# A change to a kernel

A Trainium2 kernel in raw Bass. Each change is traced through the code before it is run; then its result is given, and at the end why.

## The inputs

From the reference program:

~~~python
kernel_name = 'mk_gps_d1_gnn_r32_85af66'
~~~

The reference program's inputs, by name, type and shape:

~~~text
x: float32 [3125, 256]
src: int32 [50000]
dst: int32 [50000]
L0_gnn_W1: float32 [256, 128]
L0_gnn_b1: float32 [128]
L0_gnn_W2: float32 [128, 256]
L0_gnn_b2: float32 [256]
L0_mix_t: float32 [4]
L0_mix_w_qkv: float32 [256, 384]
L0_mix_mem_kv: float32 [2, 4, 32, 4]
L0_mix_w_out: float32 [128, 256]
L0_mix_b_out: float32 [256]
L0_mix_g_out: float32 [256]
L0_mix_g_pre: float32 [256]
L0_ffn_router_w: float32 [8, 256]
L0_ffn_w1: float32 [8, 256, 256]
L0_ffn_b1: float32 [8, 256]
L0_ffn_w2: float32 [8, 256, 256]
L0_ffn_b2: float32 [8, 256]
~~~

## The kernel

This version passes the check below. Parts that the changes do not touch are left out, as marked.

~~~python
from contextlib import ExitStack
import concourse.bass as bass
from concourse import mybir
ALU = mybir.AluOpType
ACT = mybir.ActivationFunctionType
AX = mybir.AxisListType
F32 = mybir.dt.float32
BF16 = mybir.dt.bfloat16
F16 = mybir.dt.float16
F32R = mybir.dt.float32r
I32 = mybir.dt.int32
P = 128
NODES, DIM, HID, EDGES = 3125, 256, 128, 50000
HEADS, HEAD_DIM, MEM = 4, 32, 4
EXPERTS = 8
W = 5
PT = 125
C = 5
SLOTS = C * W
WINDOWS = NODES // W
EDGE_TILES = -(-EDGES // P)
TCH = -(-EDGE_TILES // P)
TLAST = EDGE_TILES - (TCH - 1) * P
STEPS = 1024
CH = STEPS // P
KEYS = SLOTS * W
NO_NODE = 4000
NO_KEY = 1000.0
UNIT = 8
GROUP = 4
GROUPS = P // GROUP
QKV = 3 * HID
assert EDGE_TILES + WINDOWS - 1 <= STEPS and SLOTS * PT == NODES
TILE_GROUPS = [(n, min(4, SLOTS - n)) for n in range(0, SLOTS, 4)]
class Steps:
    def __init__(self, eng, sem):
        self.eng, self.sem, self.n, self.base = eng, sem, 0, 0
    def did(self, ins):
        ins.then_inc(self.sem, 1)
        self.n += 1
    def wait(self):
        self.eng.wait_ge(self.sem, self.base + self.n)
    def enter(self, i, per):
        self.start, self.per, self.base = self.n, per, i * per
    def leave(self, count):
        assert self.n - self.start == self.per, (self.n - self.start, self.per)
        self.n, self.base = self.start + count * self.per, 0
def gps_layer(nc, x, src, dst, gnn_w1, gnn_b1, gnn_w2, gnn_b2, w_qkv, mem_kv, w_out, b_out, g_out,
              g_pre, router_w, moe_w1, moe_b1, moe_w2, moe_b2, out):
    ctx = ExitStack()
    with ctx:
        def sb(name, shape, dt, scope=ctx):
            return scope.enter_context(nc.sbuf_tensor(name, shape, dt))
        def sem(name):
            return ctx.enter_context(nc.semaphore(name))
        psA, psB, psC, psD = (ctx.enter_context(nc.psum_tensor(f"ps{n}", [P, 1024], F32)) for n in "ABCD")
# ... lines 57 to 70 left out
        scale = sb("scale", [P, 2], F32)
# ... lines 72 to 84 left out
        SUMS_BYTES = (2 * CH * W * HID * 2 + W * HID * 4 + W * P * 4)
        COUNTS_BYTES = KEYS * P * 2
        HOT_BYTES = 2 * UNIT * (P + KEYS) * 2
        HS2_BYTES = SLOTS * 2 * HID * 2
        LOOP_BYTES = SUMS_BYTES + HS2_BYTES + 2 * COUNTS_BYTES + HOT_BYTES
        with ExitStack() as st:
            used = 0
            def early(name, shape, dt):
                nonlocal used
                size = {F32: 4, I32: 4, F16: 2, BF16: 2}[dt]
                for n in shape[1:]:
                    size *= n
                used += size
                return sb(name, shape, dt, st)
            def up_to(offset, name):
                nonlocal used
                assert used <= offset, (name, used, offset)
                if used < offset:
                    sb(f"before_{name}", [P, (offset - used) // 2], F16, st)
                used = offset
# ... lines 105 to 144 left out
            outside = early("outside", [P, STEPS], BF16)
            r_in = early("r_in", [P, STEPS], BF16)
            iota_s = early("iota_s", [P, STEPS], F16)
            up_to(SUMS_BYTES + HS2_BYTES, "counts")
            e_dst = early("e_dst", [P, TCH, P], I32)
            e_src = early("e_src", [P, TCH, P], I32)
            dst_w = early("dst_w", [P, TCH, P], I32)
            src_w = early("src_w", [P, TCH, P], I32)
            src_c = early("src_c", [P, TCH, P], I32)
            src_d = early("src_d", [P, TCH, P], F32)
            past = early("past", [P, TCH, STEPS], F16)
            r_hot = early("r_hot", [P, W, STEPS], BF16)
            up_to(SUMS_BYTES + HS2_BYTES + COUNTS_BYTES, "second_counts")
            xn = early("xn", [P, SLOTS, DIM], F32)
            tile_at = early("tile_at", [P, TCH, STEPS], F16)
            up_to(LOOP_BYTES, "qkv")
            qkv = early("qkv", [P, SLOTS, QKV + 1], F32)
            gout_all = early("gout_all", [P, DIM], F32)
            mix = qkv[:, :, HID:QKV]
        with ExitStack() as st:
            part2 = sb("part2", [P, 2, CH, W * HID], F16, st)
            post = sb("post", [P, W * HID], F32, st)
            aggT = sb("aggT", [P, W, P], F32, st)
            experts_from = st.pop_all()
            hs2 = sb("hs2", [P, SLOTS, 2, HID], F16, st)
            counts = sb("counts", [P, 2, P, KEYS], F16, st)
            hot_b = sb("hot_b", [P, 2, 2, P, GROUP], BF16, st)
            hot_k = sb("hot_k", [P, 2, 2, KEYS, GROUP], BF16, st)
            counts5 = counts[:, :, :, :].rearrange("p r s (a d) -> p r a d s", d=W)
        with ExitStack() as st:
            w_hi = sb("w_hi", [P, 2, EXPERTS, 2, DIM], F32R, st)
            with ExitStack() as raw:
                w_raw = sb("w_raw", [P, 2, EXPERTS, 2, DIM], F32, raw)
# ... lines 178 to 242 left out
        acc_mixed = sem("acc_mixed")
        acc_xn_ok = sem("acc_xn_ok")
        hot_ready = sem("hot_ready")
        built = sem("built")
        counts_ok = sem("counts_ok")
        summed = sem("summed")
        sums_high_ok = sem("sums_high_ok")
        sums_low_ok = sem("sums_low_ok")
# ... lines 251 to 280 left out
        hs_low_ok = sem("hs_low_ok")
# ... lines 282 to 287 left out
        second_in = sem("second_in")
        second_ok = sem("second_ok")
        stored = sem("stored")
        block = ctx.enter_context(nc.Block())
        HALVES = ((0, 312, 0), (311, 314, 1))
        assert HALVES[1][0] + HALVES[1][1] == W * PT
        def out_place(f, d):
            bank = (3 * f + d // 2) % 4
            at = 512 * (bank % 2) + DIM * (d % 2)
            return (psC, psD)[bank // 2][0:PT, at:at + DIM]
        TOKEN_PARTS = ((0, 0, W, psA[:, 0:W * P]), (1, 0, 3, psA[:, W * P:8 * P]), (1, 3, W, psC[:, 512:512 + 2 * P]))
# ... lines 299 to 301 left out
        def _(sp):
# ... lines 303 to 337 left out
            for to, frm in loads:
                sp.dma_start(to, frm).then_inc(in_w, 16)
            assert len(loads) == 17
            sp.wait_ge(summed, 2 * CH + 1)
            for i, w, loaded in ((0, moe_w1, in_w1), (1, moe_w2, in_w2)):
                sp.dma_start(w_raw[:, i, :, :, :].rearrange("p e k f -> p (e k) f"), w.rearrange("e (k p) f -> p (e k) f", p=P)).then_inc(loaded, 16)
            out_v = out.rearrange("(c p m) f -> p c (m f)", p=PT, m=W)
            for c in range(C):
                sp.wait_ge(weighted, 4 + 3 * EXPERTS * (c + 1))
                for lo, hi in ((0, 112), (112, PT)):
                    sp.dma_start(out_v[lo:hi, c], acc_v[lo:hi, c]).then_inc(stored, 16)
            sp.wait_ge(stored, 32 * C)
        IN_W = 16 * 17
        IN_EDGES = 16 * 10
# ... lines 352 to 386 left out
        CONSTS = 9
        FIRST = 9
        assert FIRST + P // UNIT == SLOTS
        @block.vector
        def _(v):
# ... lines 392 to 469 left out
            def hot_unit(slot, column):
                cols = bass.ds(column, UNIT)
                for hot, n, val in ((hot_b, P, brow), (hot_k, KEYS, key)):
                    v.tensor_tensor(hot[:, slot], iota_j[:, 0:n, :].unsqueeze(1).to_broadcast([P, 2, n, GROUP]),
                                    val[:, cols].rearrange("p (g s) -> p g s", g=2).unsqueeze(2).to_broadcast([P, 2, n, GROUP]),
                                    ALU.is_equal).then_inc(hot_ready, 1)
            qv = qkv[0:PT, :, 0:HID].rearrange("p n (h d) -> p n h d", h=HEADS)
            qr = qred[0:PT, :].rearrange("p (n h) -> p n h", h=HEADS)
            def q_block(c):
                sl = slice(W * c, W * c + W)
                return qv[:, sl], qr[:, sl], qr[:, sl].unsqueeze(3).to_broadcast([PT, W, HEADS, HEAD_DIM])
            def q_softmax_end(c):
                q, r, rb = q_block(c)
                v.wait_ge(q_exp, c + 1)
                st.did(v.tensor_reduce(r, q, AX.X, ALU.add))
                st.wait()
                st.did(v.reciprocal(r, r))
                st.wait()
                v.tensor_tensor(q, q, rb, ALU.mult).then_inc(q_done, 1)
            def block_done(c):
                q, r, rb = q_block(c)
                v.wait_ge(projected_qkv_ok, W * c + W)
                h = hs[0:PT, W * c:W * c + W, :]
                v.tensor_tensor(h, h, dinv[0:PT, W * c:W * c + W].unsqueeze(2).to_broadcast([PT, W, HID]), ALU.mult).then_inc(hs_ok, 1)
                st.did(v.tensor_reduce(r, q, AX.X, ALU.max))
                st.wait()
                v.tensor_tensor(q, q, rb, ALU.subtract).then_inc(q_sub, 1)
                st.did(v.tensor_reduce(kmax_of[0:PT, c, :], qkv[0:PT, W * c:W * c + W, HID:2 * HID].rearrange("p n f -> p f n"), AX.X, ALU.max))
                v.wait_ge(hs_ok, c + 1)
                st.did(v.tensor_reduce(hs_max[0:PT, c + 1:c + 2], h.rearrange("p d f -> p (d f)"), AX.X, ALU.max, apply_absolute_value=True))
            v.wait_ge(dinv_ok, 1)
            for unit in range(P // UNIT + 2):
                n = FIRST + unit - 2
                v.wait_ge(built, 2 * unit + 2)
                hot_unit(unit % 2, UNIT * unit)
                if n == FIRST + 1:
                    block_done(0)
# ... lines 507 to 544 left out
            def hs_low(c, n):
                v.wait_ge(hs_high_ok, n + 1)
                v.scalar_tensor_tensor(hs2[0:PT, bass.ds(W * c, W), 1, :], hs[0:PT, bass.ds(W * c, W), :], scale[0:PT, 0:1],
                                       hs2[0:PT, bass.ds(W * c, W), 0, :], ALU.mult, ALU.subtract).then_inc(hs_low_ok, 1)
# ... lines 549 to 582 left out
            v.wait_ge(attention_pe, 5)
            v.tensor_copy(wmix[:], psB[:, 256:256 + DIM]).then_inc(attention_dve, 1)
            for g, (n0, tiles) in enumerate(TILE_GROUPS):
                v.wait_ge(attended, g + 1)
# ... lines 587 to 589 left out
            st.did(v.tensor_scalar(small[0:PT, 3, :], small[0:PT, 3, :], 1e-12, 1.0 / DIM ** 0.5, ALU.max, ALU.mult))
            st.wait()
            v.reciprocal(mnorm[0:PT, :], small[0:PT, 3, :]).then_inc(norm_ok, 1)
            v.nop().then_inc(sums_low_ok, 2)
            v.nop().then_inc(merge_used, 1)
            v.nop().then_inc(hs_ok, 1)
            v.nop().then_inc(second_ok, 2)
            v.wait_ge(norm_ok, 1)
            v.wait_ge(projected_h_ok, SLOTS)
            st.wait()
            def hot_units(count, chunk, first, g):
                with v.Fori(0, count) as i:
                    for u in range(2):
                        v.wait_ge(built, 4 * i + 2 * (first + u + 1) + g)
                        hot_unit(u, 2 * UNIT * i + P * chunk + UNIT * (first + u))
            for layer in range(2):
                k0, g0 = CH * layer, GROUPS * (1 + CH * layer)
                def two_chunks(kp, last):
                    for par in range(2):
                        if not (last and par):
                            hot_units(7 if last else 8, 2 * kp + par + 1, 2, 2 * GROUPS * kp + (g0 + GROUPS * par))
                        v.wait_ge(sums_high_ok, 2 * kp + (k0 + par + 1))
                        hi_p, lo_p = (part2[:, part, bass.ds(2 * kp + par, 1), :].rearrange("p a f -> p (a f)") for part in range(2))
                        v.scalar_tensor_tensor(lo_p, (psB, psC)[par][:, 0:W * HID], 1.0 / P, hi_p, ALU.mult, ALU.subtract).then_inc(sums_low_ok, 1)
                with v.Fori(0, CH // 2 - layer) as kp:
                    two_chunks(kp, False)
                if layer:
                    two_chunks(CH // 2 - 1, True)
                post_v = post[0:PT, :].rearrange("p (d f) -> p d f", d=W)
                if layer == 0:
                    for c in range(C):
# ... lines 621 to 639 left out
            def token_low(c):
                v.wait_ge(token_high_ok, c + 1)
                cols = slice(W * PT * c, W * PT * (c + 1))
                v.tensor_tensor(tokT_lo[:, :, cols], tokT[:], tokT_hi[:, :, cols].bitcast(F32), ALU.subtract).then_inc(token_low_ok, 1)
# ... lines 644 to 722 left out
            def add_bias2(g, n0, tiles):
                v.wait_ge(bias2_in, g + 1)
                a = acc[0:PT, bass.ds(n0, tiles), :]
                v.tensor_tensor(a, a, (psC, psD)[g % 2][0:PT, 0:DIM * tiles].rearrange("p (t f) -> p t f", f=DIM), ALU.add).then_inc(bias2_ok, 1)
# ... lines 727 to 730 left out
            def take(base, c, f):
                v.wait_ge(down, base + (f + 3))
                v.wait_ge(weighted, 3 * base + (3 * f + 4))
                for d in range(W):
                    a = acc[0:PT, bass.ds(W * c + d, 1), :].rearrange("p a f -> p (a f)")
                    cw = comb[0:PT, bass.ds(W * c + d, 1), f:f + 1].rearrange("p a e -> p (a e)")
                    y = v.scalar_tensor_tensor(a, out_place(f, d), cw, a, ALU.mult, ALU.add)
                    if d % 2 or d == W - 1:
                        y.then_inc(weighted, 1)
# ... lines 740 to 752 left out
        def _(pe):
# ... lines 754 to 782 left out
            def transposes(n):
                pe.wait_ge(xn_ok, n + 1)
                if n >= 2:
                    pe.wait_ge(xn_transposed_ok, n - 1)
                for k in range(2):
                    m = pe.transpose(psB[:, 512 * (n % 2) + P * k:512 * (n % 2) + P * k + PT], xn[0:PT, n, P * k:P * k + P], ident[0:PT, 0:PT])
                m.then_inc(xn_transposed, 1)
            def project(n):
                if n == 0:
                    pe.wait_ge(wcat_ok, 2)
                pe.wait_ge(xn_transposed_ok, n + 1)
                if n >= 2:
                    pe.wait_ge(projected_h_ok, n - 1)
                    pe.wait_ge(projected_qkv_ok, n - 1)
                for k in range(2):
                    m = pe.matmul(psC[0:PT, 512 * (n % 2):512 * (n % 2) + 512], xnT[:, n % 2, k, :], wcat[:, k, :], start=(k == 0), stop=(k == 1))
                m.then_inc(projected, 1)
            def build(g, j, slot, ps):
                if j % 2 == 0:
                    pe.wait_ge(hot_ready, g + 2)
                bank = 512 * (j % 2)
                for q in range(GROUP):
                    m = pe.matmul(ps[:, bank + KEYS * q:bank + KEYS * q + KEYS], hot_b[:, slot, j % 2, :, q], hot_k[:, slot, j % 2, :, q],
                                  start=True, stop=True)
                m.then_inc(built, 1)
            pe.nop().then_inc(built, 4)
            transposes(0)
            for n in range(SLOTS):
                if n + 1 < SLOTS:
# ... lines 812 to 815 left out
                if n >= FIRST:
                    for j in range(2):
                        g = 2 * (n - FIRST) + j
                        if g >= 4:
                            pe.wait_ge(counts_ok, g - j)
                        build(g, j, (n - FIRST) % 2, (psA, psD)[(n - FIRST) % 2])
            def spread_scale(layer):
                pe.wait_ge(max_ok, layer + 1)
                pe.transpose(psD[0:1, 768:768 + PT], hs_max[0:PT, 0:1], ident[0:PT, 0:PT]).then_inc(max_in, 1)
                pe.wait_ge(pow_ok, layer + 1)
                pe.matmul(psD[:, 896:898], ones_row[:, :], top_hs[:, 2:4], start=True, stop=True).then_inc(pow_in, 1)
            pe.wait_ge(attention_dve, 1)
            pe.wait_ge(counts_ok, GROUPS + 2)
            pe.transpose(psA[:, 0:PT], kmax[0:PT, :], ident[0:PT, 0:PT]).then_inc(attention_pe, 1)
            pe.wait_ge(attention_dve, 3)
            pe.wait_ge(projected_qkv_ok, SLOTS)
            pe.transpose(psB[0:MEM, 0:P], mem_k[:], ident[:, :])
            pe.transpose(psB[0:MEM, 256:256 + P], mem_v[:], ident[:, :])
            pe.matmul(psA[:, 256:256 + P], kmax_mat[:], ident[:, :], start=True, stop=True).then_inc(attention_pe, 1)
            spread_scale(0)
            pe.wait_ge(attention_dve, 9)
# ... lines 837 to 847 left out
            def q_transposes(g):
                if g >= 2:
                    pe.wait_ge(q_transposed_ok, g - 1)
                n0, tiles = TILE_GROUPS[g]
                for t in range(tiles):
                    m = pe.transpose(psD[:, 512 * (g % 2) + PT * t:512 * (g % 2) + PT * t + PT], qkv[0:PT, n0 + t, 0:HID], ident[0:PT, 0:PT])
                m.then_inc(q_transposed, 1)
# ... lines 855 to 867 left out
                for t in range(tiles):
                    m = pe.matmul((psC, psB)[g % 2][0:PT, DIM * t:DIM * t + DIM], qT[:, g % 2, PT * t:PT * t + PT], wmix[:], start=True, stop=True)
                m.then_inc(attended, 1)
            def add_slot(par, a, start):
                ca = counts5[0:PT, par, a, :, :]
                ha = hs2[0:PT, a, :, :]
                for d in range(W):
                    for part in range(2):
                        m = pe.matmul((psB, psC)[par][:, HID * d:HID * d + HID], ca[:, d, :], ha[:, part, :],
                                      start=start and part == 0 and d % 4 == 0, stop=part == 1, skip_group_check=True)
                return m
            def merge(c, used, ps=psD):
                pe.wait_ge(merge_used, used)
                for lo, hi in ((0, 512), (512, W * HID)):
                    for k in range(CH):
                        for part in range(2):
                            m = pe.matmul(ps[0:PT, lo:hi], sel[:, k, bass.ds(PT * c, PT)], part2[:, part, k, lo:hi],
                                          start=(k == 0 and part == 0), stop=(k == CH - 1 and part == 1))
                m.then_inc(merged, 1)
            pe.nop().then_inc(down, 2)
            pe.wait_ge(consts, 9)
            pe.nop().then_inc(second_in, 1)
            pe.nop().then_inc(summed, 1)
            pe.wait_ge(attended_ok, len(TILE_GROUPS))
            for layer in range(2):
                k0, g0 = CH * layer, GROUPS * (1 + CH * layer)
                if layer:
                    spread_scale(layer)
                def two_chunks(kp, last):
                    for par in range(2):
                        pe.wait_ge(counts_ok, 2 * GROUPS * kp + (g0 + GROUPS * par + 2))
                        pe.wait_ge(sums_low_ok, 2 * kp + (k0 + par + 1))
                        pe.wait_ge(hs_low_ok, C * layer + 1)
                        add_slot(par, 0, True)
                        due = 1
                        for j in range(0 if last and par else GROUPS):
                            g = 2 * GROUPS * kp + (g0 + GROUPS * par + j)
                            if j % 2 == 0:
                                pe.wait_ge(counts_ok, g)
                            build(g, j, j // 2 % 2, (psA, psD)[j // 2 % 2])
                            while GROUPS * due < (SLOTS - 3) * (j + 1):
                                if due % W == 0:
                                    pe.wait_ge(hs_low_ok, C * layer + due // W + 1)
                                add_slot(par, due, False)
                                due += 1
                        for a in range(due, SLOTS):
                            m = add_slot(par, a, False)
                        m.then_inc(summed, 1)
                with pe.Fori(0, CH // 2 - layer) as kp:
                    two_chunks(kp, False)
                if layer:
                    two_chunks(CH // 2 - 1, True)
                pe.wait_ge(sums_low_ok, k0 + CH + 1 + (1 - layer))
                if layer == 0:
                    pe.wait_ge(counts_ok, GROUPS * (CH + 1) + 2)
                    for c in range(C):
                        merge(c, max(c, 1), (psD, psA)[c % 2])
            def merge_transposed(c):
                if c:
                    pe.wait_ge(second_sums_ok, 2 * c)
                for d in range(W):
                    o = psD[:, PT * d:PT * d + PT] if d < 4 else psD[:, 512:512 + PT]
                    for part in range(2):
                        pe.matmul(o, hs2[0:PT, W * c + d, part, :], diag[0:PT, 0:PT], start=part == 0, stop=False)
                    for k in range(CH):
                        if k == CH - 1 and c == 0 and d == 0:
                            pe.wait_ge(sums_low_ok, 2 * CH + 2)
                        for part in range(2):
                            m = pe.matmul(o, part2[:, part, k, HID * d:HID * d + HID], sel[:, k, PT * c:PT * c + PT],
                                          start=False, stop=(k == CH - 1 and part == 1))
                m.then_inc(merged, 1)
            def times_w2(c):
                pe.wait_ge(second_sums_ok, 2 * c + 2)
                pe.wait_ge(second_ok, 2 * c + 2)
                for d in range(W):
                    o = psB[0:PT, DIM * d:DIM * d + DIM] if d < 4 else psC[0:PT, 0:DIM]
                    m = pe.matmul(o, aggT[:, d, 0:PT], w2g[:], start=True, stop=True)
                m.then_inc(second_in, 1)
            def token_transposes(c):
                pe.wait_ge(tok_ok, c + 1)
                pe.wait_ge(token_full_ok, 3 * c + 3)
                for j in range(2 * W):
                    o = psA[:, P * j:P * j + PT] if j < 8 else psC[:, 512 + P * (j - 8):512 + P * (j - 8) + PT]
                    m = pe.transpose(o, tok[0:PT, j % W, P * (j // W):P * (j // W) + P], ident[0:PT, 0:PT])
                m.then_inc(tok_transposed, 1)
            THREE = ((0, 0), (0, 1), (1, 0))
            def logits(c):
                pe.wait_ge(token_full_ok, 3 * c + 6)
                for d in range(W):
                    out_cols = psC[0:PT, bass.ds(768 + EXPERTS * W * c + EXPERTS * d, EXPERTS)]
                    for k in range(2):
                        m = pe.matmul(out_cols, tokT[:, k, PT * d:PT * d + PT], wr[:, k, :], start=(k == 0), stop=(k == 1))
                m.then_inc(logit_in, 1)
# ... lines 961 to 972 left out
            def comb_transposes(g, tiles):
                if g == 0:
                    pe.wait_ge(comb3_ok, 1)
                if g >= 2:
                    pe.wait_ge(comb_transposed_ok, g - 1)
                for t in range(tiles):
                    m = pe.transpose(psA[0:96, 512 * (g % 2) + PT * t:512 * (g % 2) + PT * t + PT], comb3[0:PT, 4 * g + t, :], ident[0:PT, 0:PT])
                m.then_inc(comb_transposed, 1)
            def bias2(g, tiles):
                pe.wait_ge(comb_transposed_ok, g + 1)
                if g >= 2:
                    pe.wait_ge(bias2_ok, g - 1)
                for t in range(tiles):
                    m = pe.matmul((psC, psD)[g % 2][0:PT, DIM * t:DIM * t + DIM], combT[:, g % 2, PT * t:PT * t + PT], eb2[:], start=True, stop=True)
                m.then_inc(bias2_in, 1)
# ... lines 988 to 992 left out
            def up(E, c, e):
                for h in range(2):
                    pe.wait_ge(hidden_ok, 2 * E + (h + 3))
                    for n, (at, size, _) in enumerate(HALVES):
                        for i, (a, b) in enumerate(THREE):
                            for k in range(2):
                                m = pe.matmul((psA, psB)[h][:, 512 * n:512 * n + size], (w_hi, w_lo)[a][:, 0, e, k, P * h:P * h + P],
                                              (tokT_hi, tokT_lo)[b][:, k, bass.ds(W * PT * c + at, size)],
                                              start=(i == 0 and k == 0), stop=(i == 2 and k == 1))
                    m.then_inc(upped, 1)
# ... lines 1003 to 1022 left out
        def _(act):
# ... lines 1024 to 1026 left out
            act.wait_ge(xn_square_ok, 1)
            act.activation(xnorm[0:PT, :], xnorm[0:PT, :], ACT.Sqrt).then_inc(std_ok, 1)
            act.wait_ge(xnorm_ok, 1)
            act.nop().then_inc(counts_ok, 2)
            def xn_copy(n):
                act.wait_ge(xn_transposed, n + 1)
                if n >= 2:
                    act.wait_ge(projected, n - 1)
                act.copy(xnT[:, n % 2, :, :], psB[:, 512 * (n % 2):512 * (n % 2) + 256].rearrange("p (k q) -> p k q", k=2)[:, :, 0:PT]).then_inc(xn_transposed_ok, 1)
            def q_exponential(c):
                act.wait_ge(q_sub, c + 1)
                act.activation(qkv[0:PT, W * c:W * c + W, 0:HID], qkv[0:PT, W * c:W * c + W, 0:HID], ACT.Exp).then_inc(q_exp, 1)
            def take_counts(g, par, col, ps):
                act.wait_ge(built, g + 6)
                act.copy(counts[:, par, bass.ds(col, UNIT), :].rearrange("p (h s) j -> p h (s j)", h=2),
                         ps[:, :].rearrange("p (h x) -> p h x", h=2)[:, :, 0:GROUP * KEYS]).then_inc(counts_ok, 2)
            xn_copy(0)
            for n in range(SLOTS):
                if n + 1 < SLOTS:
                    xn_copy(n + 1)
                act.wait_ge(projected, n + 1)
                act.copy(hs[0:PT, n, :], psC[0:PT, 512 * (n % 2):512 * (n % 2) + HID]).then_inc(projected_h_ok, 1)
                act.activation(qkv[0:PT, n, 0:QKV], psC[0:PT, 512 * (n % 2) + HID:512 * (n % 2) + 512], ACT.Copy,
                               scale=xnorm[0:PT, n:n + 1]).then_inc(projected_qkv_ok, 1)
                if n == FIRST - 4:
                    act.wait_ge(degree_ok, 1)
                    act.activation(small[0:PT, 1, :], small[0:PT, 0, :], ACT.Sqrt).then_inc(degree_root_ok, 1)
                if n >= FIRST:
                    unit = n - FIRST
                    take_counts(2 * unit, 0, UNIT * unit, (psA, psD)[unit % 2])
                if n > FIRST + 2 and n % W == 2:
                    q_exponential(n // W - 2)
            q_exponential(C - 2)
            q_exponential(C - 1)
            for c in range(C):
                act.wait_ge(k_sub, c + 1)
                act.activation(qkv[0:PT, W * c:W * c + W, HID:2 * HID], qkv[0:PT, W * c:W * c + W, HID:2 * HID], ACT.Exp).then_inc(k_exp, 1)
            act.wait_ge(attention_dve, 6)
            act.activation(memkT[:], memkT[:], ACT.Exp).then_inc(k_exp, 1)
            def hs_high(layer):
                act.wait_ge(scale_ok, layer + 1)
                with act.Fori(0, C) as c:
                    act.activation(hs2[0:PT, bass.ds(W * c, W), 0, :], hs[0:PT, bass.ds(W * c, W), :], ACT.Copy, scale=scale[0:PT, 0:1]).then_inc(hs_high_ok, 1)
            hs_high(0)
            def squares(g):
                act.wait_ge(attended_ok, g + 1)
                for n in range(4 * g, min(4 * g + 4, SLOTS)):
                    sa.did(act.activation(xn[0:PT, n, :], mix[0:PT, n, :], ACT.Square, accum_out=small[0:PT, 2, n:n + 1]))
            act.wait_ge(xn_free, 1)
            for g, (n0, tiles) in enumerate(TILE_GROUPS):
                act.wait_ge(q_transposed, g + 1)
                if g >= 2:
                    act.wait_ge(attended, g - 1)
                act.copy(qT[:, g % 2, 0:PT * tiles], psD[:, 512 * (g % 2):512 * (g % 2) + PT * tiles]).then_inc(q_transposed_ok, 1)
                if g >= 2:
                    squares(g - 2)
# ... lines 1083 to 1085 left out
            act.activation(small[0:PT, 3, :], small[0:PT, 2, :], ACT.Sqrt).then_inc(attended_norm_ok, 1)
            act.nop().then_inc(hidden_ok, 4)
            act.nop().then_inc(token_full_ok, 3)
            act.preload_act_table(ACT.Copy)
            act.wait_ge(acc_xn_ok, 1)
            for layer in range(2):
                k0, g0 = CH * layer, GROUPS * (1 + CH * layer)
                if layer:
                    act.wait_ge(merged, C)
                def two_chunks(kp, last):
                    for par in range(2):
                        if not (last and par):
                            act.wait_ge(summed, 2 * kp + (k0 + par + 1))
                            with act.Fori(0, 8) as i:
                                for u in range(2):
                                    take_counts(2 * GROUPS * kp + 4 * i + (g0 + GROUPS * par + 2 * u), 1 - par, 2 * UNIT * i + UNIT * u, (psA, psD)[u])
                        act.wait_ge(summed, 2 * kp + (k0 + par + 2))
                        act.activation(part2[:, 0, bass.ds(2 * kp + par, 1), :].rearrange("p a f -> p (a f)"), (psB, psC)[par][:, 0:W * HID],
                                       ACT.Copy, scale=1.0 / P).then_inc(sums_high_ok, 1)
                with act.Fori(0, CH // 2 - layer) as kp:
                    two_chunks(kp, False)
                if layer:
                    two_chunks(CH // 2 - 1, True)
                if layer == 0:
                    hs_high(1)
            def agg_copy(c):
                act.wait_ge(merged, C + c + 1)
                act.wait_ge(second_in, c + 1)
                act.copy(aggT[:, 0:4, 0:PT], psD[:, 0:4 * PT].rearrange("p (d q) -> p d q", d=4)).then_inc(second_sums_ok, 1)
                act.copy(aggT[:, 4, 0:PT], psD[:, 512:512 + PT]).then_inc(second_sums_ok, 1)
            def std(c):
                act.wait_ge(var_ok, c + 2)
                act.activation(small[0:PT, 3, 0:W], small[0:PT, 2, 0:W], ACT.Sqrt).then_inc(std_ok, 1)
            def token_high(c):
                act.wait_ge(tok_transposed, c + 1)
                if c:
                    act.wait_ge(logit_in, c)
                    act.wait_ge(token_low_ok, c)
                for k, d0, d1, ps in TOKEN_PARTS:
                    act.copy(tokT[:, k, PT * d0:PT * d1].rearrange("p (d q) -> p d q", q=PT),
                             ps.rearrange("p (d q) -> p d q", q=P)[:, :, 0:PT]).then_inc(token_full_ok, 1)
                act.wait_ge(token_full_ok, 3 * c + 6)
                act.copy(tokT_hi[:, :, W * PT * c:W * PT * (c + 1)], tokT[:]).then_inc(token_high_ok, 1)
            def weights_high(i):
                act.wait_ge((in_w1, in_w2)[i], 16)
                act.copy(w_hi[:, i], w_raw[:, i]).then_inc(w_hi_ok, 1)
# ... lines 1132 to 1168 left out
_INS = ['x', 'src', 'dst', 'L0_gnn_W1', 'L0_gnn_b1', 'L0_gnn_W2', 'L0_gnn_b2', 'L0_mix_w_qkv', 'L0_mix_mem_kv', 'L0_mix_w_out',
        'L0_mix_b_out', 'L0_mix_g_out', 'L0_mix_g_pre', 'L0_ffn_router_w', 'L0_ffn_w1', 'L0_ffn_b1', 'L0_ffn_w2', 'L0_ffn_b2']
_OUTS = [((NODES, DIM), 'float32')]
def kernel(**inputs):
# ... lines 1173 to 1178 left out
    for name in _INS:
        a = _np.ascontiguousarray(inputs[name])
        arrays[f"in_{name}_dram"] = a
        args.append(nc.dram_tensor(f"in_{name}_dram", a.shape, _mybir.dt.from_np(a.dtype), kind="ExternalInput").ap())
    for i, (shape, dtype) in enumerate(_OUTS):
        dt = _mybir.dt.from_np(_np.dtype(dtype))
        args.append(nc.dram_tensor(f"out_{i}_dram", shape, dt, kind="ExternalOutput").ap())
# ... lines 1186 to 1190 left out
~~~

## The check

Each version is built for the chip and then run in the instruction-level simulator with its race detector on. The run must end, and the outputs must be finite and agree with the reference within bounds. A version can fail by a data race, a semaphore race, a deadlock, NaN or inf, wrong values, a read of memory that it has not written, or a refusal by the build. The simulator fills memory that was never written with NaN and refuses most reads of bytes that still belong to an earlier tile.

## Change 1, to the kernel above

~~~diff
--- before.py
+++ after.py
@@ -28,7 +28,10 @@
 NO_KEY = 1000.0
 UNIT = 8
 GROUP = 4
-GROUPS = P // GROUP
+UNITS = P // UNIT
+BUFFERS = 3
+SPILLED = CH - BUFFERS
+SECOND_ORDER = [*range(SPILLED, CH), *range(SPILLED)]
 QKV = 3 * HID
 assert EDGE_TILES + WINDOWS - 1 <= STEPS and SLOTS * PT == NODES
 TILE_GROUPS = [(n, min(4, SLOTS - n)) for n in range(0, SLOTS, 4)]
@@ -86,7 +89,7 @@
         COUNTS_BYTES = KEYS * P * 2
         HOT_BYTES = 2 * UNIT * (P + KEYS) * 2
         HS2_BYTES = SLOTS * 2 * HID * 2
-        LOOP_BYTES = SUMS_BYTES + HS2_BYTES + 2 * COUNTS_BYTES + HOT_BYTES
+        COUNTS_AT = SUMS_BYTES + HS2_BYTES + HOT_BYTES
         with ExitStack() as st:
             used = 0
             def early(name, shape, dt):
@@ -145,7 +148,8 @@
             outside = early("outside", [P, STEPS], BF16)
             r_in = early("r_in", [P, STEPS], BF16)
             iota_s = early("iota_s", [P, STEPS], F16)
-            up_to(SUMS_BYTES + HS2_BYTES, "counts")
+            tile_at = early("tile_at", [P, TCH, STEPS], F16)
+            up_to(COUNTS_AT, "counts")
             e_dst = early("e_dst", [P, TCH, P], I32)
             e_src = early("e_src", [P, TCH, P], I32)
             dst_w = early("dst_w", [P, TCH, P], I32)
@@ -154,10 +158,9 @@
             src_d = early("src_d", [P, TCH, P], F32)
             past = early("past", [P, TCH, STEPS], F16)
             r_hot = early("r_hot", [P, W, STEPS], BF16)
-            up_to(SUMS_BYTES + HS2_BYTES + COUNTS_BYTES, "second_counts")
+            up_to(COUNTS_AT + COUNTS_BYTES, "second_counts")
             xn = early("xn", [P, SLOTS, DIM], F32)
-            tile_at = early("tile_at", [P, TCH, STEPS], F16)
-            up_to(LOOP_BYTES, "qkv")
+            up_to(COUNTS_AT + 2 * COUNTS_BYTES, "qkv")
             qkv = early("qkv", [P, SLOTS, QKV + 1], F32)
             gout_all = early("gout_all", [P, DIM], F32)
             mix = qkv[:, :, HID:QKV]
@@ -167,10 +170,11 @@
             aggT = sb("aggT", [P, W, P], F32, st)
             experts_from = st.pop_all()
             hs2 = sb("hs2", [P, SLOTS, 2, HID], F16, st)
-            counts = sb("counts", [P, 2, P, KEYS], F16, st)
             hot_b = sb("hot_b", [P, 2, 2, P, GROUP], BF16, st)
             hot_k = sb("hot_k", [P, 2, 2, KEYS, GROUP], BF16, st)
+            counts = sb("counts", [P, BUFFERS, P, KEYS], F16, st)
             counts5 = counts[:, :, :, :].rearrange("p r s (a d) -> p r a d s", d=W)
+        kept = nc.dram_tensor("kept_counts", [SPILLED, P, P * KEYS], F16).ap()
         with ExitStack() as st:
             w_hi = sb("w_hi", [P, 2, EXPERTS, 2, DIM], F32R, st)
             with ExitStack() as raw:
@@ -288,6 +292,8 @@
         second_in = sem("second_in")
         second_ok = sem("second_ok")
         stored = sem("stored")
+        kept_ok = [sem(f"kept_ok{k}") for k in range(SPILLED)]
+        back_ok = [sem(f"back_ok{k}") for k in range(SPILLED)]
         block = ctx.enter_context(nc.Block())
         HALVES = ((0, 312, 0), (311, 314, 1))
         assert HALVES[1][0] + HALVES[1][1] == W * PT
@@ -338,7 +344,15 @@
             for to, frm in loads:
                 sp.dma_start(to, frm).then_inc(in_w, 16)
             assert len(loads) == 17
-            sp.wait_ge(summed, 2 * CH + 1)
+            for k in range(SPILLED):
+                sp.wait_ge(counts_ok, UNITS * (k + 1))
+                sp.dma_start(kept[k], counts[:, k % BUFFERS].rearrange("p s j -> p (s j)")).then_inc(kept_ok[k], 16)
+            for k in range(SPILLED):
+                sp.wait_ge(kept_ok[k], 16)
+                sp.wait_ge(summed, CH + k + 1)
+                sp.dma_start(counts[:, SECOND_ORDER[k] % BUFFERS if k < BUFFERS else (SPILLED + k) % BUFFERS].rearrange("p s j -> p (s j)"),
+                             kept[k]).then_inc(back_ok[k], 16)
+            sp.wait_ge(summed, 2 * CH)
             for i, w, loaded in ((0, moe_w1, in_w1), (1, moe_w2, in_w2)):
                 sp.dma_start(w_raw[:, i, :, :, :].rearrange("p e k f -> p (e k) f"), w.rearrange("e (k p) f -> p (e k) f", p=P)).then_inc(loaded, 16)
             out_v = out.rearrange("(c p m) f -> p c (m f)", p=PT, m=W)
@@ -498,9 +512,10 @@
                 v.wait_ge(hs_ok, c + 1)
                 st.did(v.tensor_reduce(hs_max[0:PT, c + 1:c + 2], h.rearrange("p d f -> p (d f)"), AX.X, ALU.max, apply_absolute_value=True))
             v.wait_ge(dinv_ok, 1)
-            for unit in range(P // UNIT + 2):
+            for unit in range(UNITS + 2):
                 n = FIRST + unit - 2
-                v.wait_ge(built, 2 * unit + 2)
+                if unit >= 2:
+                    v.wait_ge(built, 2 * unit - 2)
                 hot_unit(unit % 2, UNIT * unit)
                 if n == FIRST + 1:
                     block_done(0)
@@ -590,31 +605,26 @@
             st.did(v.tensor_scalar(small[0:PT, 3, :], small[0:PT, 3, :], 1e-12, 1.0 / DIM ** 0.5, ALU.max, ALU.mult))
             st.wait()
             v.reciprocal(mnorm[0:PT, :], small[0:PT, 3, :]).then_inc(norm_ok, 1)
-            v.nop().then_inc(sums_low_ok, 2)
             v.nop().then_inc(merge_used, 1)
             v.nop().then_inc(hs_ok, 1)
             v.nop().then_inc(second_ok, 2)
             v.wait_ge(norm_ok, 1)
             v.wait_ge(projected_h_ok, SLOTS)
             st.wait()
-            def hot_units(count, chunk, first, g):
-                with v.Fori(0, count) as i:
-                    for u in range(2):
-                        v.wait_ge(built, 4 * i + 2 * (first + u + 1) + g)
-                        hot_unit(u, 2 * UNIT * i + P * chunk + UNIT * (first + u))
+            def sums_low(place, chunk, nth):
+                v.wait_ge(sums_high_ok, nth + 1)
+                v.scalar_tensor_tensor(part2[:, 1, chunk, :], (psB, psC)[place % 2][:, 0:W * HID], 1.0 / P, part2[:, 0, chunk, :],
+                                       ALU.mult, ALU.subtract).then_inc(sums_low_ok, 1)
             for layer in range(2):
-                k0, g0 = CH * layer, GROUPS * (1 + CH * layer)
-                def two_chunks(kp, last):
-                    for par in range(2):
-                        if not (last and par):
-                            hot_units(7 if last else 8, 2 * kp + par + 1, 2, 2 * GROUPS * kp + (g0 + GROUPS * par))
-                        v.wait_ge(sums_high_ok, 2 * kp + (k0 + par + 1))
-                        hi_p, lo_p = (part2[:, part, bass.ds(2 * kp + par, 1), :].rearrange("p a f -> p (a f)") for part in range(2))
-                        v.scalar_tensor_tensor(lo_p, (psB, psC)[par][:, 0:W * HID], 1.0 / P, hi_p, ALU.mult, ALU.subtract).then_inc(sums_low_ok, 1)
-                with v.Fori(0, CH // 2 - layer) as kp:
-                    two_chunks(kp, False)
-                if layer:
-                    two_chunks(CH // 2 - 1, True)
+                if layer == 0:
+                    for k in range(CH):
+                        for unit in range(UNITS * (k + 1) + 2, min(UNITS * (k + 2) + 2, UNITS * CH)):
+                            v.wait_ge(built, 2 * unit - 2)
+                            hot_unit(unit % 2, UNIT * unit)
+                        sums_low(k, k, k)
+                else:
+                    for i, k in enumerate(SECOND_ORDER):
+                        sums_low(i, k, CH + i)
                 post_v = post[0:PT, :].rearrange("p (d f) -> p d f", d=W)
                 if layer == 0:
                     for c in range(C):
@@ -800,12 +810,13 @@
             def build(g, j, slot, ps):
                 if j % 2 == 0:
                     pe.wait_ge(hot_ready, g + 2)
+                    if g >= 4:
+                        pe.wait_ge(counts_ok, g // 2 - 1)
                 bank = 512 * (j % 2)
                 for q in range(GROUP):
                     m = pe.matmul(ps[:, bank + KEYS * q:bank + KEYS * q + KEYS], hot_b[:, slot, j % 2, :, q], hot_k[:, slot, j % 2, :, q],
                                   start=True, stop=True)
                 m.then_inc(built, 1)
-            pe.nop().then_inc(built, 4)
             transposes(0)
             for n in range(SLOTS):
                 if n + 1 < SLOTS:
@@ -816,8 +827,6 @@
                 if n >= FIRST:
                     for j in range(2):
                         g = 2 * (n - FIRST) + j
-                        if g >= 4:
-                            pe.wait_ge(counts_ok, g - j)
                         build(g, j, (n - FIRST) % 2, (psA, psD)[(n - FIRST) % 2])
             def spread_scale(layer):
                 pe.wait_ge(max_ok, layer + 1)
@@ -825,7 +834,7 @@
                 pe.wait_ge(pow_ok, layer + 1)
                 pe.matmul(psD[:, 896:898], ones_row[:, :], top_hs[:, 2:4], start=True, stop=True).then_inc(pow_in, 1)
             pe.wait_ge(attention_dve, 1)
-            pe.wait_ge(counts_ok, GROUPS + 2)
+            pe.wait_ge(counts_ok, UNITS)
             pe.transpose(psA[:, 0:PT], kmax[0:PT, :], ident[0:PT, 0:PT]).then_inc(attention_pe, 1)
             pe.wait_ge(attention_dve, 3)
             pe.wait_ge(projected_qkv_ok, SLOTS)
@@ -868,8 +877,8 @@
                 for t in range(tiles):
                     m = pe.matmul((psC, psB)[g % 2][0:PT, DIM * t:DIM * t + DIM], qT[:, g % 2, PT * t:PT * t + PT], wmix[:], start=True, stop=True)
                 m.then_inc(attended, 1)
-            def add_slot(par, a, start):
-                ca = counts5[0:PT, par, a, :, :]
+            def add_slot(buf, par, a, start):
+                ca = counts5[0:PT, buf, a, :, :]
                 ha = hs2[0:PT, a, :, :]
                 for d in range(W):
                     for part in range(2):
@@ -887,41 +896,42 @@
             pe.nop().then_inc(down, 2)
             pe.wait_ge(consts, 9)
             pe.nop().then_inc(second_in, 1)
-            pe.nop().then_inc(summed, 1)
             pe.wait_ge(attended_ok, len(TILE_GROUPS))
             for layer in range(2):
-                k0, g0 = CH * layer, GROUPS * (1 + CH * layer)
-                if layer:
-                    spread_scale(layer)
-                def two_chunks(kp, last):
-                    for par in range(2):
-                        pe.wait_ge(counts_ok, 2 * GROUPS * kp + (g0 + GROUPS * par + 2))
-                        pe.wait_ge(sums_low_ok, 2 * kp + (k0 + par + 1))
-                        pe.wait_ge(hs_low_ok, C * layer + 1)
-                        add_slot(par, 0, True)
+                if layer == 0:
+                    for k in range(CH):
+                        pe.wait_ge(counts_ok, UNITS * (k + 1))
+                        if k >= 2:
+                            pe.wait_ge(sums_low_ok, k - 1)
+                        pe.wait_ge(hs_low_ok, 1)
+                        add_slot(k % BUFFERS, k % 2, 0, True)
                         due = 1
-                        for j in range(0 if last and par else GROUPS):
-                            g = 2 * GROUPS * kp + (g0 + GROUPS * par + j)
-                            if j % 2 == 0:
-                                pe.wait_ge(counts_ok, g)
+                        for j in range(2 * UNITS if k < CH - 1 else 0):
+                            g = 2 * UNITS * (k + 1) + j
                             build(g, j, j // 2 % 2, (psA, psD)[j // 2 % 2])
-                            while GROUPS * due < (SLOTS - 3) * (j + 1):
-                                if due % W == 0:
-                                    pe.wait_ge(hs_low_ok, C * layer + due // W + 1)
-                                add_slot(par, due, False)
+                            while 2 * UNITS * due < (SLOTS - 3) * (j + 1):
+                                if k == 0 and due % W == 0:
+                                    pe.wait_ge(hs_low_ok, due // W + 1)
+                                add_slot(k % BUFFERS, k % 2, due, False)
                                 due += 1
                         for a in range(due, SLOTS):
-                            m = add_slot(par, a, False)
+                            m = add_slot(k % BUFFERS, k % 2, a, False)
                         m.then_inc(summed, 1)
-                with pe.Fori(0, CH // 2 - layer) as kp:
-                    two_chunks(kp, False)
-                if layer:
-                    two_chunks(CH // 2 - 1, True)
-                pe.wait_ge(sums_low_ok, k0 + CH + 1 + (1 - layer))
-                if layer == 0:
-                    pe.wait_ge(counts_ok, GROUPS * (CH + 1) + 2)
+                    pe.wait_ge(sums_low_ok, CH)
+                    pe.wait_ge(counts_ok, UNITS * CH)
                     for c in range(C):
                         merge(c, max(c, 1), (psD, psA)[c % 2])
+                else:
+                    spread_scale(layer)
+                    for i, k in enumerate(SECOND_ORDER):
+                        if i >= BUFFERS:
+                            pe.wait_ge(back_ok[k], 16)
+                        pe.wait_ge(sums_low_ok, CH + i - 1)
+                        for a in range(SLOTS):
+                            if i == 0 and a % W == 0:
+                                pe.wait_ge(hs_low_ok, C + a // W + 1)
+                            m = add_slot((SPILLED + i) % BUFFERS, i % 2, a, a == 0)
+                        m.then_inc(summed, 1)
             def merge_transposed(c):
                 if c:
                     pe.wait_ge(second_sums_ok, 2 * c)
@@ -929,12 +939,12 @@
                     o = psD[:, PT * d:PT * d + PT] if d < 4 else psD[:, 512:512 + PT]
                     for part in range(2):
                         pe.matmul(o, hs2[0:PT, W * c + d, part, :], diag[0:PT, 0:PT], start=part == 0, stop=False)
-                    for k in range(CH):
-                        if k == CH - 1 and c == 0 and d == 0:
-                            pe.wait_ge(sums_low_ok, 2 * CH + 2)
+                    for k in SECOND_ORDER:
+                        if k == SECOND_ORDER[-1] and c == 0 and d == 0:
+                            pe.wait_ge(sums_low_ok, 2 * CH)
                         for part in range(2):
                             m = pe.matmul(o, part2[:, part, k, HID * d:HID * d + HID], sel[:, k, PT * c:PT * c + PT],
-                                          start=False, stop=(k == CH - 1 and part == 1))
+                                          start=False, stop=(k == SECOND_ORDER[-1] and part == 1))
                 m.then_inc(merged, 1)
             def times_w2(c):
                 pe.wait_ge(second_sums_ok, 2 * c + 2)
@@ -1027,7 +1037,6 @@
             act.wait_ge(xn_square_ok, 1)
             act.activation(xnorm[0:PT, :], xnorm[0:PT, :], ACT.Sqrt).then_inc(std_ok, 1)
             act.wait_ge(xnorm_ok, 1)
-            act.nop().then_inc(counts_ok, 2)
             def xn_copy(n):
                 act.wait_ge(xn_transposed, n + 1)
                 if n >= 2:
@@ -1036,10 +1045,16 @@
             def q_exponential(c):
                 act.wait_ge(q_sub, c + 1)
                 act.activation(qkv[0:PT, W * c:W * c + W, 0:HID], qkv[0:PT, W * c:W * c + W, 0:HID], ACT.Exp).then_inc(q_exp, 1)
-            def take_counts(g, par, col, ps):
-                act.wait_ge(built, g + 6)
-                act.copy(counts[:, par, bass.ds(col, UNIT), :].rearrange("p (h s) j -> p h (s j)", h=2),
-                         ps[:, :].rearrange("p (h x) -> p h x", h=2)[:, :, 0:GROUP * KEYS]).then_inc(counts_ok, 2)
+            def take_counts(unit):
+                k, u = unit // UNITS, unit % UNITS
+                if u == 0 and k == 2:
+                    act.wait_ge(acc_mixed, 1)
+                if u == 0 and k >= BUFFERS:
+                    act.wait_ge(summed, k - BUFFERS + 1)
+                    act.wait_ge(kept_ok[k - BUFFERS], 16)
+                act.wait_ge(built, 2 * unit + 2)
+                act.copy(counts[:, k % BUFFERS, UNIT * u:UNIT * u + UNIT, :].rearrange("p (h s) j -> p h (s j)", h=2),
+                         (psA, psD)[unit % 2][:, :].rearrange("p (h x) -> p h x", h=2)[:, :, 0:GROUP * KEYS]).then_inc(counts_ok, 1)
             xn_copy(0)
             for n in range(SLOTS):
                 if n + 1 < SLOTS:
@@ -1052,8 +1067,7 @@
                     act.wait_ge(degree_ok, 1)
                     act.activation(small[0:PT, 1, :], small[0:PT, 0, :], ACT.Sqrt).then_inc(degree_root_ok, 1)
                 if n >= FIRST:
-                    unit = n - FIRST
-                    take_counts(2 * unit, 0, UNIT * unit, (psA, psD)[unit % 2])
+                    take_counts(n - FIRST)
                 if n > FIRST + 2 and n % W == 2:
                     q_exponential(n // W - 2)
             q_exponential(C - 2)
@@ -1089,25 +1103,19 @@
             act.preload_act_table(ACT.Copy)
             act.wait_ge(acc_xn_ok, 1)
             for layer in range(2):
-                k0, g0 = CH * layer, GROUPS * (1 + CH * layer)
-                if layer:
+                def sums_high(place, chunk, nth):
+                    act.wait_ge(summed, nth + 1)
+                    act.activation(part2[:, 0, chunk, :], (psB, psC)[place % 2][:, 0:W * HID], ACT.Copy, scale=1.0 / P).then_inc(sums_high_ok, 1)
+                if layer == 0:
+                    for k in range(CH):
+                        for unit in range(UNITS * (k + 1), min(UNITS * (k + 2), UNITS * CH)):
+                            take_counts(unit)
+                        sums_high(k, k, k)
+                    hs_high(1)
+                else:
                     act.wait_ge(merged, C)
-                def two_chunks(kp, last):
-                    for par in range(2):
-                        if not (last and par):
-                            act.wait_ge(summed, 2 * kp + (k0 + par + 1))
-                            with act.Fori(0, 8) as i:
-                                for u in range(2):
-                                    take_counts(2 * GROUPS * kp + 4 * i + (g0 + GROUPS * par + 2 * u), 1 - par, 2 * UNIT * i + UNIT * u, (psA, psD)[u])
-                        act.wait_ge(summed, 2 * kp + (k0 + par + 2))
-                        act.activation(part2[:, 0, bass.ds(2 * kp + par, 1), :].rearrange("p a f -> p (a f)"), (psB, psC)[par][:, 0:W * HID],
-                                       ACT.Copy, scale=1.0 / P).then_inc(sums_high_ok, 1)
-                with act.Fori(0, CH // 2 - layer) as kp:
-                    two_chunks(kp, False)
-                if layer:
-                    two_chunks(CH // 2 - 1, True)
-                if layer == 0:
-                    hs_high(1)
+                    for i, k in enumerate(SECOND_ORDER):
+                        sums_high(i, k, CH + i)
             def agg_copy(c):
                 act.wait_ge(merged, C + c + 1)
                 act.wait_ge(second_in, c + 1)
~~~

### Trace

1. The diff, hunk by hunk.
- Constants: UNITS=16, BUFFERS=3, SPILLED=8-3=5, SECOND_ORDER=[5,6,7,0,1,2,3,4].
- Layout: `tile_at` moves in front of "counts"; COUNTS_AT replaces LOOP_BYTES; `counts` gets three buffers and follows `hot_b`/`hot_k`; DRAM `kept` is added.
- Semaphores: five `kept_ok`, five `back_ok`.
- SP: five spills, five reloads, then `summed` 16 before `w_raw`.
- Vector: `built` offsets lose the 4, the `sums_low_ok` nop goes, loops are unrolled, `sums_low` is new.
- PE: `build` holds the `counts_ok` wait; `built` and `summed` nops go; layer 1 only sums kept counts; the common `sums_low_ok` wait after the loops is split.
- `merge_transposed` runs in SECOND_ORDER.
- ACT: `counts_ok` nop goes, `take_counts(unit)` increments by 1, `sums_high` is new.

2. Space. SUMS=20480+2560+2560=25600; HS2=12800; HOT=8096; COUNTS=32000. COUNTS_AT=46496. The loop tensors end at 46496+96000=142496. The early ones put `qkv` at 110496, as before, and reach 110496+38500+1024=150020. The peak does not grow. TCH=4, so six 2048-byte arrays plus 8192 plus 10240 give 30720, under 32000. `xn` takes 25600 of the next 32000. The assertion `used <= offset` for "counts" needs `iota_s` to end by 46496-8192=38304; the preceding allocations are left out, so this stays open.

3. Aliases. Does `hot_b` clobber something new? It lies at 38400..46496, under `tile_at` if the assertion held. Before, `hot_b` began at 102400 and `tile_at` covered 96000..104192, so the first hot unit already overwrote part of it after `dinv_ok`. Buffer 1 covers `xn`, and ACT has `act.wait_ge(acc_xn_ok, 1)` before its loop. Buffer 2 covers 110496..142496, inside `qkv`; the guard is `act.wait_ge(acc_mixed, 1)` at unit 32. The increment of `acc_mixed` is not printed, so its completeness cannot be checked.

4. Hot units against builds. Unit 2 waits `built` 2, meaning unit 0 is finished. Unit 18 waits 34, units 0..16. Unit 33 waits 64, units 0..31. Vector loop k=0 makes 18..33, k=6 makes 114..127, k=7 none. `build` with g=32 waits `hot_ready` 34, two increments for each of units 0..16, and `counts_ok` 15, so unit 14 has left psA. At g=254 it waits `counts_ok` 126, so unit 125 has left psD. Removing the nops balances these numbers.

5. Could layer 0 stop? PE chunk 0 builds units 16..31 as Vector supplies them; ACT takes them, then waits `summed` 1. Its high part releases Vector's `sums_low(0)`, which goes on to units 34 and up, while 32 and 33 already exist for chunk 1. Chunk 2 waits `sums_low_ok` 1, its psB predecessor. ACT at unit 48 waits `summed` 1 and `kept_ok[0]` 16; the SP spill of chunk 0 needs only `counts_ok` 16. No cycle appears. In chunk 0 the `due` waits fall at 5, 10, 15, 20, and PE ends with all hs2 blocks awaited.

6. Spill and reload. Writers at k=3..7 wait `kept_ok[k-3]`, exactly the five spilled chunks, plus `summed` k-2. Each DMA has its own semaphore and full 16, which the Trainium skill requires for all data to have landed. Reload buffers for k=0..4 come out as 2,0,1,2,0. PE buffers for i=0..7 are 2,0,1,2,0,1,2,0. Reload k follows `summed` 9+k, so step i=k is over, and step i=k+3 waits `back_ok[k]`. Chunk 0 is read from buffer 2 at i=3, chunk 4 from buffer 0 at i=7. This matches. The DMA endpoints are SBUF and DRAM, and every partition of `counts` is written by the ACT copy.

7. Second-layer PSUM. `pe.wait_ge(sums_low_ok, CH + i - 1)` gives 7 at i=0, 8 at i=1, 9 at i=2. At i=2 the low part of i=0 is done, so psB is free. At i=7 the value is 14, meaning eight of layer 0 and i=0..5 of layer 1. ACT writes `part2` again only after `merged` C, so layer 0's merges are safe.

8. What waits remain between the last sum and `merge_transposed(0)`? Before, both layers ended with `pe.wait_ge(sums_low_ok, k0 + CH + 1 + (1 - layer))`. For layer 1 that is 8+8+1=17; less the nop's 2, it is 15 real increments, so the first seven chunks of layer 1. The eighth came from `2 * CH + 2`, which is 16 real increments. Now layer 0 keeps `pe.wait_ge(sums_low_ok, CH)`, and the else branch has no wait after its loop. Only the 14 from i=7 stands.

9. Trace of `merge_transposed(0)`, d=0: hs2 matmuls, then k=5,6,7,0,1,2,3,4. The guard `if k == SECOND_ORDER[-1]` fires only at k=4, for 16. Chunk 3 is SECOND_ORDER[6]. Its high half is written by ACT after `summed` 15, and its low half by Vector, which increments `sums_low_ok` to 15. PE reads `part2[:, part, 3, ...]` having waited 14 only.

10. Does another printed path order that read? `back_ok[4]` follows `summed` 13 and knows nothing of i=6. PE's own `summed` increments only release the writers. `hs_low_ok` concerns hs2, written before the sums. `second_sums_ok` is awaited only if c is nonzero. The sum of i=7 usually gives ACT and Vector time to finish chunk 3, but elapsed time is no order, and PE queue order says nothing about ACT or Vector. The call site lies in left-out lines, so an unseen wait there cannot be excluded; yet the former explicit 15 covered precisely this chunk.

11. The remaining places. `w_raw` waits `summed` 16, equal to the old 17 with its nop, after the last read of counts. The final stop flag sits on SECOND_ORDER[-1], the last matmul issued. Floating-point order changes slightly only. Ten more semaphores are few against the 256 on the core, of which some are reserved, though the existing count is not fully printed.

12. Weighing. The counts, buffers and reloads balance. Two things cannot be closed, the `tile_at` assertion and the meaning of `acc_mixed`. The concrete fault is the lost wait for the fifteenth `sums_low_ok`: PE's read of `part2` chunk 3 is unordered with the ACT and Vector writes. Values may well be right in time, so the race detector should be what stops this version.

Verdict before the run: it fails with a data race (chance of passing: 14 in 100).

### Result

The version failed with a data race.

~~~text
RaceCondition: Single-core race (core 0)
READ(part2) without proper synchronization with prior op WRITE(part2) which is Activation instruction #275, but this READ is only synchronized with Activation instructions through #274.
Prior Instruction I-9651 : ACT Activation wait:S[summed]>=15 out=[dt.float16@part2_set+1920:[[10240, 128], [1, 640]]] in=[dt.float32@psB_set:[[1024, 128], [1, 640]], 0, 0.0078125, 0] func=ActivationFunctionType.Copy  update:S[sums_high_ok]++1
Current Instruction I-7761 :  PE Matmult out=[dt.float32@psD_set:[[1024, 128], [1, 125]]] in=[dt.float16@sel_set+1875:[[5000, 128], [1, 125]], dt.float16@part2_set+1920:[[10240, 128], [1, 128]]] start_tensor_calc=False stop_tensor_calc=False tile_size=(128, 128) tile_position=(0, 0) 
~~~

## Trying a fix

Step 9 found this: ACT I-9651, waiting `summed` 15, writes `part2+1920`, which is 3 * 640, the high half of chunk 3. PE I-7761 reads it after only 14 low sums. PE needs `sums_low_ok` 15 after its layer 1 loop.

~~~diff
--- before.py
+++ after.py
@@ -933,4 +933,5 @@
                             m = add_slot((SPILLED + i) % BUFFERS, i % 2, a, a == 0)
                         m.then_inc(summed, 1)
+                    pe.wait_ge(sums_low_ok, 2 * CH - 1)
             def merge_transposed(c):
                 if c:
~~~

Vector reaches `sums_low_ok` 15 only after ACT's high part of chunk 3 and its own low part, so both halves precede the read. The existing wait for 16 covers chunk 4. The new wait comes after PE has issued every sum, so it adds no cycle. The message passed the build and all of layer 0; the risk left is a later race over `psD`, `w_raw` or other memory used in left-out lines. Chance of passing: 87 in 100.

The patched version passed the check.

The run confirms that the wait for 15 closes the reported race and that no other fault shows in the check; the patched version was not run on a chip. It is a cure that keeps the whole change. It gives up an overlap: PE may no longer start the `hs2` matmuls and the earlier chunks of `merge_transposed(0)` before the fifteenth low sum. A guard for 15 inside it instead, at `SECOND_ORDER[-2]` with c and d both 0, would by the printed code keep that; it was not run.

## Why change 1 failed

The Trainium skill's overview states the rule: engines run independently and only semaphores order them. Before the change, `pe.wait_ge(sums_low_ok, k0 + CH + 1 + (1 - layer))` protected the read of the seventh chunk summed in layer 1, which was then chunk 6 and is now chunk 3. Vector waits for `sums_high_ok` 15 before its fifteenth increment, so one wait orders both halves. A chip has the same gap; whether it would read stale bytes is unclear, since the last step's matmuls leave the writers time.

The trace in hindsight. The forecast of a data race was right, and steps 8 and 9 decided it.

The doubt in step 10 about an unseen wait at the left-out call site is settled by the race. The `tile_at` assertion in step 2 held, since the version was built. `acc_mixed` in step 3 rested on left-out lines; the patched version kept that wait and passed, so the checker finds no race there. Step 10's remark that time would usually suffice is an estimate, not run. Its remark that the former 15 covered precisely this chunk is wrong: in the old order chunk 3 was the fourth summed and the wait for 14 already covered it; what the 15 added was the seventh, chunk 6. Step 3 gives `hot_b` the range of both hot tensors: `hot_b` ends at 42496 and `hot_k` at 46496. That they lie under `tile_at` does not follow from the assertion either, since `tile_at` starts where `iota_s` ends, which is not printed.

To carry over. When a loop shared by two layers is split into branches, list each wait that stood after it and find its value in both branches. Then compare the last count awaited with the first read of every chunk in the consumer's new order.
